# A change to a kernel

A Trainium2 kernel in raw Bass. Each change is traced through the code before it is run; then its result is given, and at the end why.

## The inputs

The reference program's inputs, by name, type and shape:

~~~text
x: float32 [64, 64, 128]
ctx_1024: float32 [64, 64, 128]
itok_BxS2_0_2047: int32 [64, 64]
mask_BxSxS2_bf1: bool [64, 64, 64]
g_xattn: float32 [4]
g_ffn: float32 [4]
L0_xattn_Wq: float32 [128, 128]
L0_xattn_bq: float32 [128]
L0_xattn_Wk: float32 [128, 128]
L0_xattn_bk: float32 [128]
L0_xattn_Wv: float32 [128, 128]
L0_xattn_bv: float32 [128]
L0_xattn_Wo: float32 [128, 128]
L0_xattn_bo: float32 [128]
L0_ffn_w_gate: int32 [384, 128]
L0_ffn_w_up: int32 [384, 128]
L0_ffn_w_down: int32 [128, 384]
L1_xattn_Wk: float32 [128, 128]
L1_xattn_bk: float32 [128]
L1_xattn_Wq: float32 [128, 128]
L1_xattn_bq: float32 [128]
L1_xattn_Wv: float32 [128, 128]
L1_xattn_bv: float32 [128]
L1_xattn_Wo: float32 [128, 128]
L1_xattn_bo: float32 [128]
L1_ffn_router_w: float32 [128, 8]
L1_ffn_router_b: float32 [8]
L1_ffn_w1: float32 [8, 128, 256]
L1_ffn_w2: float32 [8, 128, 256]
L1_ffn_w3: float32 [8, 256, 128]
L2_xattn_W_q: float32 [128, 128]
L2_xattn_b_q: float32 [128]
L2_xattn_W_k: float32 [128, 128]
L2_xattn_b_k: float32 [128]
L2_xattn_W_v: float32 [128, 128]
L2_xattn_b_v: float32 [128]
L2_xattn_W_o: float32 [128, 128]
L2_xattn_b_o: float32 [128]
L2_ffn_w_fc: float32 [512, 128]
L2_ffn_b_fc: float32 [512]
L2_ffn_w_proj: float32 [128, 512]
L2_ffn_b_proj: float32 [128]
L3_xattn_Wq: float32 [128, 128]
L3_xattn_bq: float32 [128]
L3_xattn_Wk: float32 [128, 128]
L3_xattn_bk: float32 [128]
L3_xattn_Wv: float32 [128, 128]
L3_xattn_bv: float32 [128]
L3_xattn_Wo: float32 [128, 128]
L3_xattn_bo: float32 [128]
L3_ffn_gate_w: float32 [512, 128]
L3_ffn_up_w: float32 [512, 128]
L3_ffn_down_w: float32 [128, 512]
L3_ffn_s_in: float32 [1]
L3_ffn_s_in_down: float32 [1]
~~~

## The kernel

This version passes the check below. Parts that the changes do not touch are left out, as marked.

~~~python
from contextlib import ExitStack
import concourse.bass as bass
from concourse import mybir
F32 = mybir.dt.float32
BF16 = mybir.dt.bfloat16
I32 = mybir.dt.int32
U32 = mybir.dt.uint32
U8 = mybir.dt.uint8
ALU = mybir.AluOpType
ACT = mybir.ActivationFunctionType
AX = mybir.AxisListType
P = 128
B, S, D = 64, 64, 128
T = B * S // P
NS = 2
IT = T // NS
H, HD = 16, 8
RG, HL = 4, 4
VW = HD + 1
SCALE = HD ** -0.5
MASKED = 2.0 ** 100
F0, F0C = 384, 3
E, CAP, EH = 8, 1024, 256
HALF = CAP // 2
SLOTS = E * CAP
F2 = 512
Q32, Q16 = 32, 16
XW, QW = NS * D, NS * (D + F2)
QMAX = 3 * F2
EXPONENT = 0x7F800000
WARM_UP = 16
STAGES = 8
LN_AFTER = {0: 0, 1: 1, 2: 2, 4: 3, 5: 4, 6: 5}
C_ID, C_TRI, C_ONE, C_DUP, C_CAUSAL = 0, 128, 256, 384, 512
C_PAR, C_PAIR, C_REV, C_EPS, C_HALF = 576, 578, 580, 588, 590
C_SIX = 591
C_END = 593
def flamingo(nc, x_d, ctx_d, mask_d, gx_d, gf_d, attn_d, f0_d, moe_d, f2_d, f3_d, const_d, out_d):
    def attention_order(eng, half):
        half(0, 0, 0, None, None, None)
        half(1, 0, 1, 0, None, None)
        half(0, 1, 1, 0, 0, None)
        with eng.Fori(0, IT - 2) as j:
            half(1, j + 1, j + 2, j + 1, j, j)
            half(0, j + 2, j + 2, j + 1, j + 1, j)
        half(1, IT - 1, None, IT - 1, IT - 2, IT - 2)
        half(0, None, None, IT - 1, IT - 1, IT - 2)
        half(1, None, None, None, IT - 1, IT - 1)
        half(0, None, None, None, None, IT - 1)
    def ffn_order(eng, half):
        half(1, 0, None, None)
        half(0, 0, 0, None)
        with eng.Fori(0, IT - 1) as j:
            half(1, j + 1, j, j)
            half(0, j + 1, j + 1, j)
        half(1, None, IT - 1, IT - 1)
        half(0, None, None, IT - 1)
    def pair_order(eng, step):
        step(0, 0, None, None, None)
        step(1, 1, None, 0, None)
        step(2, 2, 0, 1, None)
        with eng.Fori(0, IT - 3) as j:
            step(j + 3, j + 3, j + 1, j + 2, j)
        step(IT, None, IT - 2, IT - 1, IT - 3)
        step(IT + 1, None, IT - 1, None, IT - 2)
        step(IT + 2, None, None, None, IT - 1)
    with ExitStack() as stack:
        def sb(name, shape, dt=F32):
            return stack.enter_context(nc.sbuf_tensor(name, shape, dt))
        def sem(name):
            return stack.enter_context(nc.semaphore(name))
        def sems(name):
            return [sem(f"{name}{s}") for s in range(NS)]
        slots_d = [nc.dram_tensor(f"slots{k}", [SLOTS, D], F32, kind="Internal").ap() for k in range(2)]
        eo_d = nc.dram_tensor("expert_out", [SLOTS, D], F32, kind="Internal").ap()
        cst = sb("cst", [P, C_END])
        ident, tri, ones = cst[:, C_ID:C_ID + P], cst[:, C_TRI:C_TRI + P], cst[:, C_ONE:C_ONE + P]
        one_row = cst[0:1, C_ONE:C_ONE + P]
        parity = cst[:, C_PAR:C_PAR + 2]
        pair = cst[:, C_PAIR:C_PAIR + 2]
        rev = cst[:, C_REV:C_REV + E]
        eps2 = cst[:, C_EPS:C_EPS + 2]
        neg_half = cst[:, C_HALF:C_HALF + 1]
        six, twelve = cst[:, C_SIX:C_SIX + 1], cst[:, C_SIX + 1:C_SIX + 2]
        ident_b = sb("ident_b", [P, P], BF16)
        dup_b = sb("dup_b", [S, P], BF16)
# ... lines 87 to 108 left out
        w0T = sb("w0T", [P, 3, F0C, P])
        tg0_127 = sb("tg0_127", [P, 1])
        rw = sb("rw", [D, E])
        rb = sb("rb", [1, E])
# ... lines 113 to 139 left out
        oT = [sb(f"oT{s}", [D, P]) for s in range(NS)]
        gate = [sb(f"gate{s}", [P, F2]) for s in range(NS)]
        hid = [sb(f"hid{s}", [P, F2]) for s in range(NS)]
        xqT = [sb(f"xqT{s}", [D, P], BF16) for s in range(NS)]
        hqT = [sb(f"hqT{s}", [P, F2], BF16) for s in range(NS)]
# ... lines 145 to 155 left out
        hid_in = [q_in[:, XW + s * F2:XW + (s + 1) * F2] for s in range(NS)]
        sc_all = sb("sc_all", [P, T * E])
        r_a = sb("r_a", [P, T * E])
        oh = sb("oh", [P, 2, T * E])
# ... lines 160 to 172 left out
        ga = [[sm[s][:, k * HALF:(k + 1) * HALF] for k in range(2)] for s in range(NS)]
        us, gg = pr, hid
        gT = [q_r[:, s * HALF:(s + 1) * HALF] for s in range(NS)]
        ps = stack.enter_context(nc.psum_tensor("ps", [P, 8, 512], F32))
        def bank(s, n):
            return ps[:, 4 * s + n, :]
        def bank_b(s, n):
            return ps[:, 4 * s + n, :].bitcast(BF16)
# ... lines 181 to 188 left out
        stats0, mv0 = sem("stats0"), sem("mv0")
        xn_ready, xnT_psum, xnT_ready, y_ready, x_done = (sems(n) for n in ("xn_ready", "xnT_psum", "xnT_ready", "y_ready", "x_done"))
        stats_ready, aggr_ready, mv_ready, rstd_ready = (sems(n) for n in ("stats_ready", "aggr_ready", "mv_ready", "rstd_ready"))
        x_biased = sems("x_biased")
        ctxt_ready, kv_psum, kv_ready, q_psum, qbd_ready = (sems(n) for n in ("ctxt_ready", "kv_psum", "kv_ready", "q_psum", "qbd_ready"))
        s_psum, rowmax_ready, sm_ready, smT_psum, p_ready = (sems(n) for n in ("s_psum", "rowmax_ready", "sm_ready", "smT_psum", "p_ready"))
        o_psum, rden_ready, o_ready, oT_psum, oT_ready = (sems(n) for n in ("o_psum", "rden_ready", "o_ready", "oT_psum", "oT_ready"))
        gu_psum, gate_ready, h0_ready = (sems(n) for n in ("gu_psum", "gate_ready", "h0_ready"))
        h_psum, hid_ready, hqT_psum, hqT_ready = (sems(n) for n in ("h_psum", "hid_ready", "hqT_psum", "hqT_ready"))
        quant_step, quotients, clip_step, clipped, q_ready = (sems(n) for n in (
# ... lines 199 to 207 left out
        GG = 4
# ... lines 209 to 213 left out
        def _(sp):
# ... lines 215 to 239 left out
            def load_weights(p, e):
                for n in range(2):
                    sp.dma_start(ew[p][:, n, :], moe_d[2 + n].rearrange("e d h -> d e h")[:, bass.ds(e, 1), :].rearrange("d e h -> d (e h)")
                                 ).then_inc(ew_in[p], 16)
                sp.dma_start(ew[p][:, 2, :].rearrange("p (c d) -> p c d", d=D),
                             moe_d[4].rearrange("e (c p) d -> p (e c) d", p=P)[:, bass.ds(2 * e, 2), :]).then_inc(ew_in[p], 16)
            def load_slots(s, e):
                for k in range(2):
                    sp.dma_start(ga[s][k].rearrange("p (c d) -> p c d", d=D),
                                 slots_d[k].rearrange("(n p) d -> p n d", p=P)[:, bass.ds(8 * e + 4 * s, 4), :]).then_inc(slots_in[s], 16)
            def store_eo(s, e):
                sp.wait_ge(eo_ready[s], e + 2)
                sp.dma_start(eo_d.rearrange("(n p) d -> p n d", p=P)[:, bass.ds(8 * e + 4 * s, 4), :],
                             eo_sb[:, bass.ds((2 * e + s) * HALF, HALF)].rearrange("p (c d) -> p c d", d=D)).then_inc(eo_stored[s], 16)
            for p in range(2):
                load_weights(p, p)
# ... lines 256 to 258 left out
            def expert(e, p, more_slots, more_weights):
                if more_slots:
                    for s in range(NS):
                        sp.wait_ge(gT_psum[s], e + 1)
                        load_slots(s, e + 1)
                if more_weights:
                    for s in range(NS):
                        sp.wait_ge(eo_psum[s], e + 1)
                    load_weights(p, e + 2)
                for s in range(NS):
                    store_eo(s, e)
            with sp.Fori(0, E // 2 - 1) as j:
                for p in range(2):
                    expert(2 * j + p, p, True, True)
            expert(E - 2, 0, True, False)
            expert(E - 1, 1, False, False)
            with sp.Fori(0, IT) as i:
                for s in range(NS):
                    t = i * NS + s
                    sp.wait_ge(x_done[s], IT * 7 + i + 1)
                    sp.dma_start(out_d.rearrange("b s d -> (b s) d").rearrange("(t p) d -> p t d", p=P)[:, bass.ds(t, 1), :],
                                 x_sb[:, bass.ds(t * D, D)].rearrange("p (a d) -> p a d", a=1)).then_inc(out_done, 16)
            sp.wait_ge(out_done, 16 * T)
        @block.tensor
        def _(pe):
# ... lines 284 to 314 left out
            def warm_up(to):
                for _ in range(WARM_UP):
                    nc.tensor.matmul(to, ident_b[:, :], wT[:, 0, :], start=True, stop=True)
            def turn_xn(k, i, s):
                pe.wait_ge(xn_ready[s], IT * k + i + 1)
                nc.tensor.transpose(bank(s, 0)[:, 0:P], xn[s][:, :], ident).then_inc(xnT_psum[s], 1)
            def attention(l):
                k = 2 * l
                def half(x, new, ahead, other, old, oldest):
                    y = 1 - x
                    if old is not None:
                        pe.wait_ge(p_ready[x], IT * l + old + 1)
                    if new is not None:
                        turn_xn(k, new, x)
                        pe.wait_ge(ctxt_ready[x], IT * l + new + 1)
                        nc.tensor.matmul(bank(x, 1)[:, 0:P], wk[l][:, :], ctxt[x][:, :, 0, :], start=True, stop=True)
                        for b in range(2):
                            twice = ctxt[x][:, b, :, :].rearrange("d r q -> d (r q)")
                            last = nc.tensor.matmul(bank(x, 1)[:, (1 + b) * P:(2 + b) * P], twice, wv[l][:, :], start=True, stop=True)
                        last.then_inc(kv_psum[x], 1)
                        pe.wait_ge(xnT_ready[x], IT * k + new + 1)
                        nc.tensor.matmul(bank(x, 0)[:, P:2 * P], wq[l][:, :], xnT[x][:, :], start=True, stop=True).then_inc(q_psum[x], 1)
                    if old is not None:
                        if oldest is None:
                            warm_up(bank(x, 2))
                        for b in range(2):
                            for r in range(RG):
                                heads = vbd[x][:, b * H * VW + r * 4 * VW:b * H * VW + (r + 1) * 4 * VW].rearrange("p (a h w) -> p a h w", a=2, h=2)
                                dst = bank(x, 2)[b * S:(b + 1) * S, r * 4 * VW:(r + 1) * 4 * VW].rearrange("p (a h w) -> p a h w", a=2, h=2)
                                probs = pr[x][:, b, r * P:(r + 1) * P].rearrange("p (q h) -> p h q", h=2)
                                for h2 in range(2):
                                    last = nc.tensor.matmul(dst[:, :, h2, :], probs[:, h2, :], heads[:, :, h2, :], start=True, stop=True,
                                                            skip_group_check=True)
                        last.then_inc(o_psum[x], 1)
                    if other is not None:
                        pe.wait_ge(sm_ready[y], IT * l + other + 1)
                        for b in range(2):
                            for r in range(RG):
                                c = (2 * r + b) * P
                                last = nc.tensor.transpose(bank(y, b)[:, r * P:(r + 1) * P], sm[y][:, c:c + P], ident)
                        last.then_inc(smT_psum[y], 1)
                    if old is not None:
                        pe.wait_ge(o_ready[x], IT * l + old + 1)
                        nc.tensor.transpose(bank(y, 3)[:, 0:P], o_sb[x][:, :], ident).then_inc(oT_psum[x], 1)
                    if new is not None:
                        pe.wait_ge(qbd_ready[x], IT * l + new + 1)
                        pe.wait_ge(kv_ready[x], IT * l + new + 1)
                        if oldest is not None:
                            pe.wait_ge(x_done[y], IT * k + oldest + 1)
                        for b in range(2):
                            for r in range(RG):
                                if b == 0 and l == 1:
                                    lowered = amask[:, bass.ds((new * NS + x) * 2 * S, 2 * S)].rearrange("q (b k) -> q b k", b=2).unsqueeze(2).broadcast_to([S, 2, 2, S])
                                    nc.tensor.matmul(bank(x, r)[:, 0:4 * S], dup_b[:, :], lowered, start=True, stop=False, skip_group_check=True)
                                rows = slice(32 * r, 32 * r + 32)
                                last = nc.tensor.matmul(bank(x, r)[:, 2 * b * S:(2 * b + 2) * S],
                                                        qbd[x][rows, b * S:(b + 1) * S, :].rearrange("d q h -> d (q h)"),
                                                        kT[x][rows, :, b * S:(b + 1) * S], start=(l != 1), stop=True, skip_group_check=True,
                                                        tile_position=(32 * r, 0))
                        last.then_inc(s_psum[x], 1)
                    if old is not None:
                        pe.wait_ge(oT_ready[x], IT * l + old + 1)
                        nc.tensor.matmul(bank(y, 3)[:, P:2 * P], oT[x][:, :], wo[l][:, :], start=True, stop=True).then_inc(y_ready[x], 1)
                attention_order(pe, half)
            attention(0)
            def ffn0(x, ahead, now, last_one):
                y = 1 - x
                if ahead is not None:
                    turn_xn(1, ahead, y)
                if now is not None:
                    if last_one is None:
                        warm_up(bank(x, 3))
                    pe.wait_ge(xnT_ready[x], IT * 1 + now + 1)
                    for n in range(2):
                        for c in range(F0C):
                            last = nc.tensor.matmul(bank(x, 1 + n)[:, c * P:(c + 1) * P], w0T[:, n, c, :], xnT[x][:, :], start=True, stop=True)
                    last.then_inc(gu_psum[x], 1)
                if last_one is not None:
                    pe.wait_ge(h0_ready[y], last_one + 1)
                    for c in range(F0C):
                        last = nc.tensor.matmul(bank(y, 3)[:, P:2 * P], hid[y][:, c * P:(c + 1) * P], w0T[:, 2, c, :], start=(c == 0), stop=(c == F0C - 1))
                    last.then_inc(y_ready[y], 1)
            ffn_order(pe, ffn0)
            attention(1)
            def router(x, ahead, now, last_one):
                if ahead is not None:
                    turn_xn(3, ahead, 1 - x)
                if now is not None:
                    pe.wait_ge(xnT_ready[x], IT * 3 + now + 1)
                    nc.tensor.matmul(bank(x, 3)[:, 0:E], xnT[x][:, :], rw[:, :], start=True, stop=False)
                    nc.tensor.matmul(bank(x, 3)[:, 0:E], one_row, rb[:, :], start=False, stop=True).then_inc(y_ready[x], 1)
            ffn_order(pe, router)
            pe.wait_ge(oh_ready, 2)
            for k in range(2):
                nc.tensor.matmul(ps[:, 0, k * T * E:(k + 1) * T * E], tri, oh[:, k, :], start=True, stop=True)
                last = nc.tensor.matmul(ps[:, 1, k * T * E:(k + 1) * T * E], ones, oh[:, k, :], start=True, stop=True)
            last.then_inc(count_psum, 1)
            pe.wait_ge(rows_ready, 1)
            warm_up(ps[:, 7, :])
            with pe.Fori(0, E // 2) as j:
                for p in range(2):
                    e = 2 * j + p
                    for s in range(NS):
                        pe.wait_ge(g_ready[s], e + 1)
                        for c in range(4):
                            last = nc.tensor.transpose(bank(s, 0)[:, c * P:(c + 1) * P], gg[s][:, c * P:(c + 1) * P], ident)
                        last.then_inc(gT_psum[s], 1)
                    pe.wait_ge(ew_in[p], 48 * (j + 1))
                    for s in range(NS):
                        pe.wait_ge(gT_ready[s], e + 1)
                        pe.wait_ge(eo_ready[s], e + 1)
                        for c in range(2):
                            nc.tensor.matmul(bank(s, (1, 3)[c]), ew[p][:, 1, c * P:(c + 1) * P], gT[s], start=True, stop=True)
                            nc.tensor.matmul(bank(s, (2, 0)[c]), ew[p][:, 0, c * P:(c + 1) * P], gT[s], start=True, stop=True
                                             ).then_inc(uv_psum[s], 1)
                    for s in range(NS):
                        pe.wait_ge(hT_ready[s], 2 * e + 2)
                        for q in range(4):
                            for c in range(2):
# ... lines 434 to 439 left out
            def blockwise(k, wide, down):
                f = k // 7
                def step(c, x, h, px, ph):
                    if px is None and ph is None:
                        return
                    pe.wait_ge(q_ready[f], c)
                    for s in range(NS):
                        if px is not None:
                            last = nc.tensor.transpose(bank_b(s, 0)[:, 0:P], xq[s], ident_b[:, :])
                            last.then_inc(xnT_psum[s], 1)
                        if ph is not None:
                            for n in range(4):
                                last = nc.tensor.transpose(bank_b(s, 0)[:, P + n * P:P + (n + 1) * P], hq[s][:, n * P:(n + 1) * P], ident_b[:, :])
                            last.then_inc(hqT_psum[s], 1)
                    if px is not None:
                        for s in range(NS):
                            pe.wait_ge(xnT_ready[s], IT * k + px + 1)
                            if f == 0 and h is not None:
                                pe.wait_ge(hid_ready[s], h + 1)
                            for n, w in enumerate(wide):
                                last = nc.tensor.matmul(bank(s, 1 + n), xqT[s][:, :], wT[:, w, :], start=True, stop=(f == 1))
                            if f == 0:
                                last = nc.tensor.matmul(bank(s, 1), ones_b[0:3, :], bias3[:, 0:F2], start=False, stop=True)
                            last.then_inc(h_psum[s], 1)
                    if ph is not None:
                        for s in range(NS):
                            pe.wait_ge(hqT_ready[s], IT * f + ph + 1)
                            pe.wait_ge(x_done[s], IT * k + ph)
                            for n in range(4):
                                last = nc.tensor.matmul(bank(s, 3)[:, P:2 * P], hqT[s][:, n * P:(n + 1) * P], wT[:, down, n * P:(n + 1) * P],
                                                        start=(n == 0), stop=(n == 3 and f == 1))
                            if f == 0:
                                last = nc.tensor.matmul(bank(s, 3)[:, P:2 * P], ones_b[0:3, :], bias3[:, F2:F2 + D], start=False, stop=True)
                            last.then_inc(y_ready[s], 1)
                pair_order(pe, step)
            blockwise(5, (0,), 1)
# ... lines 476 to 478 left out
        def _(act):
# ... lines 480 to 495 left out
            def empty_xnT(k, i, s):
                act.wait_ge(xnT_psum[s], IT * k + i + 1)
                nc.scalar.activation(xnT[s][:, :], bank(s, 0)[:, 0:P], ACT.Copy).then_inc(xnT_ready[s], 1)
            def attention(l):
                k = 2 * l
                def half(x, new, ahead, other, old, oldest):
                    y = 1 - x
                    if new is not None:
                        empty_xnT(k, new, x)
                        act.wait_ge(kv_psum[x], IT * l + new + 1)
                        for a in range(2):
                            nc.scalar.activation(kT[x][:, a, :], bank(x, 1)[:, 0:P], ACT.Identity, scale=pair[:, a:a + 1], bias=bkp[l][:, a:a + 1])
                        if old is not None:
                            act.wait_ge(o_psum[x], IT * l + old + 1)
                        for a in range(2):
                            part = slice(a * S, (a + 1) * S)
                            dst = vbd[x][part, :].rearrange("p (r a h w) -> p a r h w", a=2, h=2, w=VW)[:, a, :, :, 0:HD]
                            src = bank(x, 1)[part, P:3 * P].rearrange("p (r a h w) -> p a r h w", a=2, h=2, w=HD)[:, a, :, :, :]
                            last = nc.scalar.activation(dst, src, ACT.Copy)
                        last.then_inc(kv_ready[x], 1)
                    if other is not None:
                        act.wait_ge(smT_psum[y], IT * l + other + 1)
                        nc.scalar.activation(pr[y][:, :, :], ps[:, 4 * y:4 * y + 2, :], ACT.Exp, scale=SCALE).then_inc(p_ready[y], 1)
                    if old is not None:
                        act.wait_ge(oT_psum[x], IT * l + old + 1)
                        nc.scalar.activation(oT[x][:, :], bank(y, 3)[:, 0:P], ACT.Copy).then_inc(oT_ready[x], 1)
                attention_order(act, half)
            def load_table(func):
                nc.scalar.activation(g_sb[:, 0:1], tg[:, 0:1], func)
            act.wait_ge(dve_prep, 3)
            attention(0)
            def ffn0(x, ahead, now, last_one):
                if ahead is not None:
                    empty_xnT(1, ahead, 1 - x)
                if now is not None:
                    act.wait_ge(gu_psum[x], now + 1)
                    nc.scalar.activation(gate[x][:, 0:F0], bank(x, 1)[:, 0:F0], ACT.Silu, scale=1.0 / 127.0).then_inc(gate_ready[x], 1)
            load_table(ACT.Silu)
            ffn_order(act, ffn0)
            load_table(ACT.Exp)
            attention(1)
            def router(x, ahead, now, last_one):
                if ahead is not None:
                    empty_xnT(3, ahead, 1 - x)
            ffn_order(act, router)
            act.wait_ge(e_ready, 1)
            nc.scalar.activation(ge[:, 0, :], ge[:, 1, :], ACT.Exp).then_inc(e_ready, 1)
            load_table(ACT.Gelu_apprx_tanh)
            with act.Fori(0, E) as e:
                for s in range(NS):
                    act.wait_ge(gT_psum[s], e + 1)
                    nc.scalar.activation(gT[s], bank(s, 0), ACT.Copy).then_inc(gT_ready[s], 1)
                for s in range(NS):
                    for c in range(2):
                        act.wait_ge(uv_psum[s], 2 * e + c + 1)
                        nc.scalar.activation(us[s][:, c, :], bank(s, (1, 3)[c]), ACT.Copy).then_inc(us_ready[s], 1)
                for s in range(NS):
                    for c in range(2):
                        act.wait_ge(hm_ready[s], 2 * e + c + 1)
                        nc.scalar.activation(hT[s][:, c, :], us[s][:, c, :], ACT.Gelu_apprx_tanh).then_inc(hT_ready[s], 1)
            load_table(ACT.Exp)
            attention(2)
            def blockwise(k):
                f = k // 7
                def step(c, x, h, px, ph):
                    for s in range(NS):
                        if ph is not None:
                            act.wait_ge(hqT_psum[s], IT * f + ph + 1)
                        if px is not None:
                            act.wait_ge(xnT_psum[s], IT * k + px + 1)
                            nc.scalar.activation(xqT[s][:, :], bank_b(s, 0)[:, 0:P], ACT.Copy).then_inc(xnT_ready[s], 1)
                    for s in range(NS):
                        if ph is not None:
                            nc.scalar.activation(hqT[s][:, :], bank_b(s, 0)[:, P:P + F2], ACT.Copy).then_inc(hqT_ready[s], 1)
                    for s in range(NS):
                        if px is not None and f == 0:
                            act.wait_ge(quotients[f], c + 1)
                            act.wait_ge(h_psum[s], px + 1)
                            nc.scalar.activation(hid_in[s], bank(s, 1), ACT.Gelu).then_inc(hid_ready[s], 1)
                        if px is not None and f == 1:
                            act.wait_ge(h_psum[s], IT + px + 1)
                            nc.scalar.activation(gate[s][:, :], bank(s, 1), ACT.Silu, scale=unscale[:, 0:1]).then_inc(gate_ready[s], 1)
                    if f == 1 and (x is not None or h is not None):
                        r = q_r[:, 0 if x is not None else XW:QW if h is not None else XW]
                        act.wait_ge(quotients[f], c + 1)
                        nc.scalar.activation(r, r, ACT.Relu, scale=-1.0, bias=six).then_inc(clip_step[f], 1)
                        act.wait_ge(clip_step[f], c + 1)
                        nc.scalar.activation(r, r, ACT.Relu, scale=-1.0, bias=twelve).then_inc(clipped[f], 1)
# ... lines 584 to 591 left out
        def _(pool):
# ... lines 593 to 601 left out
            pool.wait_ge(dve_prep, 2)
            nc.gpsimd.partition_all_reduce(w_amax[:, :], w_max[:, :], P, bass.bass_isa.ReduceOp.max).then_inc(wamax_ready, 1)
            pool.wait_ge(mv0, T)
            nc.gpsimd.tensor_tensor(rstd_all[:, :], mv_all[:, :].rearrange("p (t c) -> p c t", c=2)[:, 1, :],
                                    neg_half.broadcast_to([P, T]), ALU.pow).then_inc(rstd_first, 1)
            pool.wait_ge(ctxT_ready, T // 4)
            def lay_context(s, t):
                src = ctxT[:, bass.ds(t * P, P)].rearrange("d (b q) -> d b q", b=2).unsqueeze(2).broadcast_to([D, 2, 2, S])
                nc.gpsimd.tensor_copy(ctxt[s][:, :, :, :], src).then_inc(ctxt_ready[s], 1)
            nc.gpsimd.tensor_copy(ctxT[:, T * P:(T + NS) * P], ctxT[:, 0:NS * P]).then_inc(pool_prep, 1)
            for s in range(NS):
                lay_context(s, s)
            pool.wait_ge(pool_prep, NS + 2 * NS + 1)
            def rstd(k, i, s):
                t = i * NS + s
                pool.wait_ge(mv_ready[s], IT * LN_AFTER[k] + i + 1)
                nc.gpsimd.tensor_tensor(rstd_all[:, bass.ds(t, 1)], mv_all[:, bass.ds(2 * t + 1, 1)], neg_half, ALU.pow).then_inc(rstd_ready[s], 1)
            def attention(l):
                def half(x, new, ahead, other, old, oldest):
                    if new is not None:
                        xt = x_sb[:, bass.ds((new * NS + x) * D, D)]
                        pool.wait_ge(xn_ready[x], IT * 2 * l + new + 1)
                        nc.gpsimd.tensor_tensor(xt, xt, y_bias_b[l][:, :], ALU.add).then_inc(x_biased[x], 1)
                        pool.wait_ge(kv_psum[x], IT * l + new + 1)
                        lay_context(x, new * NS + NS + x)
                    if oldest is not None:
                        rstd(2 * l, oldest, 1 - x)
                def half_without_rstd(x, new, ahead, other, old, oldest):
                    half(x, new, ahead, other, old, None)
                attention_order(pool, half if 2 * l in LN_AFTER else half_without_rstd)
            pool.wait_ge(dve_prep, 3)
            attention(0)
            def after_ffn(k):
                def half(x, ahead, now, last_one):
                    if last_one is not None:
                        rstd(k, last_one, 1 - x)
                return half
            ffn_order(pool, after_ffn(1))
            attention(1)
            pool.wait_ge(rows_ready, 1)
            pool.wait_ge(xn_kept, T)
            pool.wait_ge(zero_done, 16 * 8)
            for k in range(2):
                for t in range(T):
                    nc.gpsimd.indirect_dma_start(
                        slots_d[k], bass.IndirectOffsetOnAxis(ap=row_s[:, k, t:t + 1].bitcast(U32), axis=0),
                        xn_all[:, t * D:(t + 1) * D], None, bounds_check=SLOTS - 1, oob_is_err=False).then_inc(sent, 16)
            with pool.Fori(0, E) as e:
                for s in range(NS):
                    pool.wait_ge(slots_in[s], 32 * (e + 1))
                    nc.gpsimd.tensor_tensor(gg[s][:, :], ga[s][0], ga[s][1], ALU.add).then_inc(g_ready[s], 1)
            for s in range(NS):
                pool.wait_ge(eo_stored[s], 16 * E)
            for t in range(T):
                for k in range(2):
                    nc.gpsimd.indirect_dma_start(
                        got[:, k, t, :], None, eo_d, bass.IndirectOffsetOnAxis(ap=row_g[:, k, t:t + 1].bitcast(U32), axis=0),
                        bounds_check=SLOTS - 1, oob_is_err=False).then_inc(got_in[t // GG], 16)
            pool.wait_ge(mv0, 2 * T)
            nc.gpsimd.tensor_tensor(rstd_all[:, :], mv_all[:, :].rearrange("p (t c) -> p c t", c=2)[:, 1, :],
                                    neg_half.broadcast_to([P, T]), ALU.pow).then_inc(rstd_moe, 1)
            attention(2)
            def after_pair(c, x, h, px, ph):
                if ph is not None:
                    for s in range(NS):
                        rstd(5, ph, s)
            pair_order(pool, after_pair)
            attention(3)
        @block.vector
        def _(dve):
            v = nc.vector
            prep = [0]
            def then(ins):
                prep[0] += 1
                ins.then_inc(prep_step, 1)
                dve.wait_ge(prep_step, prep[0])
# ... lines 678 to 685 left out
            dve.wait_ge(x_in, 16)
            with dve.Fori(0, T) as t:
                v.bn_stats(bst[0][:, :], x_sb[:, bass.ds(t * D, D)]).then_inc(stats0, 1)
                dve.drain()
                v.bn_aggr(mv[0][:, :], bst[0][:, :]).then_inc(stats0, 1)
                dve.wait_ge(stats0, 2 * t + 2)
                v.tensor_tensor(mv_all[:, bass.ds(2 * t, 2)], mv[0][:, :], eps2, ALU.add).then_inc(mv0, 1)
            def counted(sem, base):
                count = [0]
                def link(ins):
                    count[0] += 1
                    ins.then_inc(sem, 1)
                    dve.wait_ge(sem, base + count[0])
                return link
            def blocks(a, width):
                return a.rearrange("p (n w) -> p n w", w=width)
            def over(a, width):
                return a.unsqueeze(2).broadcast_to([P, a.shape[1], width])
            BLOCK_STEPS, BLOCK_WEIGHT_STEPS = 3, 4
            def block_exponents(src, c, link):
                link(v.tensor_reduce(c, blocks(src, Q32), AX.X, ALU.max, apply_absolute_value=True))
                link(v.tensor_scalar(c.bitcast(I32), c.bitcast(I32), EXPONENT, None, ALU.bitwise_and))
                link(v.tensor_scalar(c, c, 2.0 ** -126, None, ALU.max))
            def block_lift(src, r, c):
                return v.scalar_tensor_tensor(blocks(r, Q32), over(c, Q32), 1.5 * 2.0 ** 20, blocks(src, Q32), ALU.mult, ALU.add)
            def block_lower(r, dst, c):
                return v.scalar_tensor_tensor(blocks(dst, Q32), over(c, Q32), -1.5 * 2.0 ** 20, blocks(r, Q32), ALU.mult, ALU.add)
            FP4_STEPS, FP4_WEIGHT_STEPS = 14, 16
            def fp4_scales(nb, gs, link):
                sc, c, sc8, inv = (q_s[:, n, nb] for n in range(4))
                link(v.scalar_tensor_tensor(sc, sc, 1.0 / 6.0, gs, ALU.mult, ALU.mult))
                link(v.tensor_scalar(sc, sc, 448.0, None, ALU.min))
                link(v.tensor_scalar(c.bitcast(I32), sc.bitcast(I32), EXPONENT, None, ALU.bitwise_and))
                link(v.tensor_scalar(c, c, 2.0 ** -6, None, ALU.max))
                link(v.scalar_tensor_tensor(sc, c, 1.5 * 2.0 ** 20, sc, ALU.mult, ALU.add))
                link(v.scalar_tensor_tensor(sc8, c, -1.5 * 2.0 ** 20, sc, ALU.mult, ALU.add))
                link(v.tensor_scalar(inv, sc8, 2.0 ** -9, None, ALU.max))
                link(v.reciprocal(inv, inv))
                link(v.scalar_tensor_tensor(inv, inv, 1.0 + 2.0 ** -22, gs, ALU.mult, ALU.mult))
            def fp4_quotients(src, r, m, inv, link):
                link(v.tensor_tensor(blocks(r, Q16), blocks(src, Q16), over(inv, Q16), ALU.mult))
                link(v.tensor_scalar(m.bitcast(I32), r.bitcast(I32), EXPONENT, None, ALU.bitwise_and))
                link(v.tensor_scalar(m, m, 1.0, None, ALU.max))
                link(v.scalar_tensor_tensor(r, m, 1.5 * 2.0 ** 22, r, ALU.mult, ALU.add))
            def fp4_round(r, m):
                return v.scalar_tensor_tensor(r, m, -1.5 * 2.0 ** 22, r, ALU.mult, ALU.add)
# ... lines 732 to 737 left out
            dve.wait_ge(wamax_ready, 1)
            then(v.reciprocal(s_w[:, :], w_amax[:, :]))
            then(v.tensor_scalar(s_w[:, :], s_w[:, :], 448.0 * 6.0, None, ALU.mult))
            nb = slice(0, QMAX // Q16)
            w3, w3_q = (a[:, 2:5, :].rearrange("p n d -> p (n d)") for a in (w_blk, w_q))
            link = counted(quant_step[1], 0)
            dve.wait_ge(wq_ready, 1)
            then(v.tensor_copy(blocks(gs_w[:, :], F2 // Q16), over(s_w[:, :], F2 // Q16)))
            link(v.tensor_reduce(q_s[:, 0, nb], blocks(w3, Q16), AX.X, ALU.max, apply_absolute_value=True))
            fp4_scales(nb, gs_w[:, :], link)
# ... lines 748 to 752 left out
            v.tensor_copy(gscale[:, XW // Q16:], s_io[:, 1:2].broadcast_to([P, (QW - XW) // Q16]))
            then(v.tensor_scalar(unscale[:, 0:2], s_w[:, 0:2], s_io[:, 0:1], None, ALU.mult))
            then(v.tensor_scalar(unscale[:, 2:3], s_w[:, 2:3], s_io[:, 1:2], None, ALU.mult))
            then(v.reciprocal(unscale[:, :], unscale[:, :]))
            dve.wait_ge(act_prep, 1)
            then(v.tensor_scalar(unscale[:, 2:3], unscale[:, 2:3], tg[:, 7:8], None, ALU.mult))
            v.tensor_scalar(tg0_127[:, :], tg[:, 4:5], 1.0 / 127.0, None, ALU.mult)
            then(v.tensor_copy(brow_h[:, :], brow[:, :]))
            then(v.tensor_tensor(brow[:, :], brow[:, :], brow_h[:, :], ALU.subtract))
            then(v.tensor_copy(brow_m[:, :], brow[:, :]))
            then(v.tensor_tensor(brow_l[:, :], brow[:, :], brow_m[:, :], ALU.subtract))
            then(v.tensor_scalar(bias3[:, :], brow_h[:, :], ident[0:3, 0:1], None, ALU.mult))
            then(v.scalar_tensor_tensor(bias3[:, :], brow_m[:, :], ident[0:3, 1:2], bias3[:, :], ALU.mult, ALU.add))
            then(v.scalar_tensor_tensor(bias3[:, :], brow_l[:, :], ident[0:3, 2:3], bias3[:, :], ALU.mult, ALU.add))
            dve.wait_ge(mask_in, 16)
            dve.wait_ge(ctxT_ready, T // 4)
            causal = cst[0:S, C_CAUSAL:C_CAUSAL + S].unsqueeze(1).broadcast_to([S, B, S])
            then(v.tensor_tensor(amask_f.rearrange("q (b k) -> q b k", k=S), amask_u8[:, :].rearrange("q (b k) -> q b k", k=S), causal, ALU.mult))
            then(v.tensor_scalar(amask[:, :], amask_f, -1.0, MASKED, ALU.add, ALU.mult))
            dve.wait_ge(pe_prep, 2)
            for l in range(4):
# ... lines 774 to 778 left out
            for n in range(3):
                last = v.tensor_copy(w0T[:, n, :, :].rearrange("p c d -> p (c d)"), ps[:, 3 + n, 0:F0])
            last.then_inc(dve_prep, 1)
            dve.wait_ge(dve_prep, 3)
            def norm(k, i, s, to=None):
                t = i * NS + s
                if k == 0:
                    dve.wait_ge(rstd_first, 1)
                elif k == 4:
                    dve.wait_ge(rstd_moe, 1)
                else:
                    dve.wait_ge(rstd_ready[s], IT * LN_AFTER[k - 1] + i + 1)
                mean, rs = mv_all[:, bass.ds(2 * t, 1)], rstd_all[:, bass.ds(t, 1)]
                v.tensor_scalar(xn[s][:, :] if to is None else to, x_sb[:, bass.ds(t * D, D)], mean, rs, ALU.subtract, ALU.mult).then_inc(xn_ready[s], 1)
                if k == 3:
                    v.tensor_scalar(xn_all[:, bass.ds(t * D, D)], x_sb[:, bass.ds(t * D, D)], mean, rs, ALU.subtract, ALU.mult).then_inc(xn_kept, 1)
            def residual(k, i, s, gain, through):
                t = i * NS + s
                xt = x_sb[:, bass.ds(t * D, D)]
                dve.wait_ge(y_ready[s], IT * k + i + 1)
                v.scalar_tensor_tensor(xt, bank(through, 3)[:, P:2 * P], gain, xt, ALU.mult, ALU.add).then_inc(x_done[s], 1)
            def statistics(k, i, s):
                if k not in LN_AFTER:
                    return
                t = i * NS + s
                n = IT * LN_AFTER[k] + i + 1
                dve.drain()
                v.bn_stats(bst[s][:, :], x_sb[:, bass.ds(t * D, D)]).then_inc(stats_ready[s], 1)
                dve.drain()
                v.bn_aggr(mv[s][:, :], bst[s][:, :]).then_inc(aggr_ready[s], 1)
                dve.wait_ge(aggr_ready[s], n)
                v.tensor_tensor(mv_all[:, bass.ds(2 * t, 2)], mv[s][:, :], eps2, ALU.add).then_inc(mv_ready[s], 1)
            def attention(l):
                k = 2 * l
                def half(x, new, ahead, other, old, oldest):
                    y = 1 - x
                    if new is not None:
                        dve.wait_ge(q_psum[x], IT * l + new + 1)
                        v.scalar_tensor_tensor(qbd[x][:, :, :], bank(x, 0)[:, P:2 * P].unsqueeze(2).broadcast_to([D, P, 2]), bq[l][:, :],
                                               parity.unsqueeze(1).broadcast_to([D, P, 2]), ALU.add, ALU.mult).then_inc(qbd_ready[x], 1)
                    if old is not None:
                        n = IT * l + old + 1
                        dve.wait_ge(o_psum[x], n)
                        o3 = bank(x, 2)[:, 0:H * VW].rearrange("p (h w) -> p h w", w=VW)
                        v.reciprocal(rden[x][:, :], o3[:, :, HD]).then_inc(rden_ready[x], 1)
                        dve.wait_ge(rden_ready[x], n)
                        v.tensor_tensor(o_sb[x][:, :].rearrange("p (h w) -> p h w", w=HD), o3[:, :, 0:HD],
                                        rden[x][:, :].unsqueeze(2).broadcast_to([P, H, HD]), ALU.mult).then_inc(o_ready[x], 1)
                    if oldest is not None:
                        dve.wait_ge(x_biased[y], IT * l + oldest + 1)
                        residual(k, oldest, y, tg[:, l:l + 1], x)
                        statistics(k, oldest, y)
                    if ahead is not None:
                        norm(k, ahead, y)
                    if new is not None:
                        n = IT * l + new + 1
                        dve.wait_ge(s_psum[x], n)
                        sc = ps[:, 4 * x:4 * x + 4, 0:4 * S].rearrange("p r (g k) -> p r g k", k=S)
                        v.tensor_reduce(rowmax[x][:, :].rearrange("p (r g) -> p r g", r=RG), sc, AX.X, ALU.max).then_inc(rowmax_ready[x], 1)
                        dve.wait_ge(rowmax_ready[x], n)
                        v.tensor_tensor(sm[x][:, :].rearrange("p (r g k) -> p r g k", r=RG, k=S), sc,
                                        rowmax[x][:, :].rearrange("p (r g) -> p r g", r=RG).unsqueeze(3).broadcast_to([P, RG, 4, S]),
                                        ALU.subtract).then_inc(sm_ready[x], 1)
                norm(k, 0, 0)
                attention_order(dve, half)
            attention(0)
            def ffn0(x, ahead, now, last_one):
                y = 1 - x
                if ahead is not None:
                    norm(1, ahead, y)
                if last_one is not None:
                    residual(1, last_one, y, tg0_127[:, :], y)
                    statistics(1, last_one, y)
                if now is not None:
                    dve.wait_ge(gate_ready[x], now + 1)
                    v.scalar_tensor_tensor(hid[x][:, 0:F0], bank(x, 2)[:, 0:F0], 1.0 / 127.0, gate[x][:, 0:F0], ALU.mult, ALU.mult).then_inc(h0_ready[x], 1)
            ffn_order(dve, ffn0)
            attention(1)
            def router(x, ahead, now, last_one):
                if ahead is not None:
                    norm(3, ahead, 1 - x)
                if now is not None:
                    dve.wait_ge(y_ready[x], IT * 3 + now + 1)
                    v.tensor_copy(sc_all[:, bass.ds((now * NS + x) * E, E)], bank(x, 3)[:, 0:E]).then_inc(x_done[x], 1)
            ffn_order(dve, router)
            for s in range(NS):
                dve.wait_ge(x_done[s], IT * 4)
            steps = [0]
            def link(ins):
                steps[0] += 1
                ins.then_inc(route_step, 1)
                dve.wait_ge(route_step, steps[0])
            def te(a):
                return a.rearrange("p (t e) -> p t e", e=E)
            def over_e(a):
                return a.unsqueeze(2).broadcast_to([P, T, E])
            rev3 = rev.unsqueeze(1).broadcast_to([P, T, E])
            for k in range(2):
                link(v.tensor_reduce(m_k[:, k, :], te(sc_all[:, :]), AX.X, ALU.max))
                link(v.tensor_tensor(te(r_a[:, :]), te(sc_all[:, :]), over_e(m_k[:, k, :]), ALU.is_equal))
                link(v.tensor_tensor(te(r_a[:, :]), te(r_a[:, :]), rev3, ALU.mult))
                link(v.tensor_reduce(r_k[:, k, :], te(r_a[:, :]), AX.X, ALU.max))
                v.tensor_tensor(te(oh[:, k, :]), rev3, over_e(r_k[:, k, :]), ALU.is_equal).then_inc(oh_ready, 1)
                dve.wait_ge(oh_ready, k + 1)
                if k == 0:
                    link(v.scalar_tensor_tensor(sc_all[:, :], oh[:, 0, :], -3.0e38, sc_all[:, :], ALU.mult, ALU.add))
            v.tensor_tensor(ge[:, 1, :], m_k[:, 1, :], m_k[:, 0, :], ALU.subtract).then_inc(e_ready, 1)
            dve.wait_ge(count_psum, 1)
            tot_ps = ps[:, 1, :].rearrange("p (k n) -> p k n", k=2)
            link(v.tensor_copy(tot[:, :, :], tot_ps))
            link(v.tensor_copy(pre[0][:, :, :], tot[:, :, :]))
            cur, stride = 0, 1
            while stride < T:
# ... lines 892 to 916 left out
            for s in range(NS):
                dve.sem_inc(eo_ready[s], 1)
            with dve.Fori(0, E) as e:
                for s in range(NS):
                    for c in range(2):
                        dve.wait_ge(us_ready[s], 2 * e + c + 1)
                        v.tensor_tensor(us[s][:, c, :], bank(s, (2, 0)[c]), us[s][:, c, :], ALU.mult).then_inc(hm_ready[s], 1)
                for s in range(NS):
                    dve.wait_ge(eo_psum[s], e + 1)
                    v.tensor_copy(eo_sb[:, bass.ds((e * 2 + s) * HALF, HALF)], bank(s, 1)).then_inc(eo_ready[s], 1)
            dve.wait_ge(rows_ready, 1)
            m = 0
# ... lines 929 to 946 left out
            def ffn2(c, x, h, px, ph):
                span = slice(0 if x is not None else XW, QW if h is not None else XW)
                for s in range(NS):
                    if x is not None:
                        norm(5, x, s, q_in[:, s * D:(s + 1) * D])
                        dve.wait_ge(xn_ready[s], IT * 5 + x + 1)
                    if h is not None:
                        dve.wait_ge(hid_ready[s], h + 1)
                if x is not None or h is not None:
# ... lines 956 to 962 left out
                    elif px is not None:
                        dve.wait_ge(xnT_psum[NS - 1], IT * 5 + px + 1)
                    block_lower(q_r[:, span], q_out[:, span], e).then_inc(q_ready[0], 1)
                if ph is not None:
                    for s in range(NS):
                        residual(5, ph, s, tg[:, 6:7], s)
                        statistics(5, ph, s)
            pair_order(dve, ffn2)
            attention(3)
            def ffn3(c, x, h, px, ph):
# ... lines 973 to 975 left out
                if x is not None:
                    for s in range(NS):
                        norm(7, x, s, q_in[:, s * D:(s + 1) * D])
                        dve.wait_ge(xn_ready[s], IT * 7 + x + 1)
                if h is not None:
                    for s in range(NS):
                        dve.wait_ge(gate_ready[s], IT + h + 1)
                        v.scalar_tensor_tensor(hid_in[s], bank(s, 2), unscale[:, 1:2], gate[s][:, :], ALU.mult, ALU.mult).then_inc(hid_ready[s], 1)
                        dve.wait_ge(hid_ready[s], IT + h + 1)
                if quantises:
# ... lines 986 to 996 left out
                if ph is not None:
                    for s in range(NS):
                        residual(7, ph, s, unscale[:, 2:3], s)
            pair_order(dve, ffn3)
_ATTN = [[f"L{l}_xattn_{n}" for n in (
# ... lines 1002 to 1004 left out
_MOE = ["L1_ffn_router_w", "L1_ffn_router_b", "L1_ffn_w1", "L1_ffn_w2", "L1_ffn_w3"]
_F2 = ["L2_ffn_w_fc", "L2_ffn_b_fc", "L2_ffn_w_proj", "L2_ffn_b_proj"]
_F3 = ["L3_ffn_gate_w", "L3_ffn_up_w", "L3_ffn_down_w", "L3_ffn_s_in", "L3_ffn_s_in_down"]
_OUT = (64, 64, 128)
def _constants():
    import numpy as np
    c = np.zeros((P, C_END), np.float32)
    p = np.arange(P)
# ... lines 1013 to 1024 left out
def kernel(**inputs):
    import numpy as np
    import concourse.bacc as bacc
    from concourse.bass_utils import run_bass_kernel_spmd
    nc = bacc.Bacc("TRN2", target_bir_lowering=False, num_devices=1)
    arrays = {}
    def give(name, a):
        a = np.ascontiguousarray(a)
        if a.dtype == np.bool_:
            a = a.view(np.uint8)
        arrays[f"in_{name}"] = a
        return nc.dram_tensor(f"in_{name}", a.shape, mybir.dt.from_np(a.dtype), kind="ExternalInput").ap()
    def group(names):
        return [give(n, inputs[n]) for n in names]
# ... lines 1039 to 1042 left out
    out = nc.dram_tensor("out", _OUT, F32, kind="ExternalOutput").ap()
# ... lines 1044 to 1047 left out
~~~

## The check

Each version is built for the chip and then run in the instruction-level simulator with its race detector on. The run must end, and the outputs must be finite and agree with the reference within bounds. A version can fail by a data race, a semaphore race, a deadlock, NaN or inf, wrong values, a read of memory that it has not written, or a refusal by the build. The simulator fills memory that was never written with NaN and refuses most reads of bytes that still belong to an earlier tile.

## Change 1, to the kernel above

~~~diff
--- before.py
+++ after.py
@@ -48,13 +48,17 @@
         half(1, None, None, None, IT - 1, IT - 1)
         half(0, None, None, None, None, IT - 1)
     def ffn_order(eng, half):
-        half(1, 0, None, None)
-        half(0, 0, 0, None)
-        with eng.Fori(0, IT - 1) as j:
-            half(1, j + 1, j, j)
-            half(0, j + 1, j + 1, j)
-        half(1, None, IT - 1, IT - 1)
-        half(0, None, None, IT - 1)
+        half(0, 0, None, None, None, None)
+        half(1, 0, 0, None, None, None)
+        half(0, 1, 0, 0, None, None)
+        half(1, 1, 1, 0, 0, None)
+        with eng.Fori(0, IT - 2) as j:
+            half(0, j + 2, j + 1, j + 1, j, j)
+            half(1, j + 2, j + 2, j + 1, j + 1, j)
+        half(0, None, IT - 1, IT - 1, IT - 2, IT - 2)
+        half(1, None, None, IT - 1, IT - 1, IT - 2)
+        half(0, None, None, None, IT - 1, IT - 1)
+        half(1, None, None, None, None, IT - 1)
     def pair_order(eng, step):
         step(0, 0, None, None, None)
         step(1, 1, None, 0, None)
@@ -377,7 +381,7 @@
                         nc.tensor.matmul(bank(y, 3)[:, P:2 * P], oT[x][:, :], wo[l][:, :], start=True, stop=True).then_inc(y_ready[x], 1)
                 attention_order(pe, half)
             attention(0)
-            def ffn0(x, ahead, now, last_one):
+            def ffn0(x, then, ahead, now, last_one, older):
                 y = 1 - x
                 if ahead is not None:
                     turn_xn(1, ahead, y)
@@ -391,16 +395,18 @@
                     last.then_inc(gu_psum[x], 1)
                 if last_one is not None:
                     pe.wait_ge(h0_ready[y], last_one + 1)
+                    pe.wait_ge(x_done[y], IT * 1 + last_one)
                     for c in range(F0C):
                         last = nc.tensor.matmul(bank(y, 3)[:, P:2 * P], hid[y][:, c * P:(c + 1) * P], w0T[:, 2, c, :], start=(c == 0), stop=(c == F0C - 1))
                     last.then_inc(y_ready[y], 1)
             ffn_order(pe, ffn0)
             attention(1)
-            def router(x, ahead, now, last_one):
+            def router(x, then, ahead, now, last_one, older):
                 if ahead is not None:
                     turn_xn(3, ahead, 1 - x)
                 if now is not None:
                     pe.wait_ge(xnT_ready[x], IT * 3 + now + 1)
+                    pe.wait_ge(x_done[x], IT * 3 + now)
                     nc.tensor.matmul(bank(x, 3)[:, 0:E], xnT[x][:, :], rw[:, :], start=True, stop=False)
                     nc.tensor.matmul(bank(x, 3)[:, 0:E], one_row, rb[:, :], start=False, stop=True).then_inc(y_ready[x], 1)
             ffn_order(pe, router)
@@ -524,7 +530,7 @@
                 nc.scalar.activation(g_sb[:, 0:1], tg[:, 0:1], func)
             act.wait_ge(dve_prep, 3)
             attention(0)
-            def ffn0(x, ahead, now, last_one):
+            def ffn0(x, then, ahead, now, last_one, older):
                 if ahead is not None:
                     empty_xnT(1, ahead, 1 - x)
                 if now is not None:
@@ -534,7 +540,7 @@
             ffn_order(act, ffn0)
             load_table(ACT.Exp)
             attention(1)
-            def router(x, ahead, now, last_one):
+            def router(x, then, ahead, now, last_one, older):
                 if ahead is not None:
                     empty_xnT(3, ahead, 1 - x)
             ffn_order(act, router)
@@ -632,9 +638,9 @@
             pool.wait_ge(dve_prep, 3)
             attention(0)
             def after_ffn(k):
-                def half(x, ahead, now, last_one):
-                    if last_one is not None:
-                        rstd(k, last_one, 1 - x)
+                def half(x, then, ahead, now, last_one, older):
+                    if older is not None:
+                        rstd(k, older, x)
                 return half
             ffn_order(pool, after_ffn(1))
             attention(1)
@@ -842,24 +848,30 @@
                 norm(k, 0, 0)
                 attention_order(dve, half)
             attention(0)
-            def ffn0(x, ahead, now, last_one):
+            def ffn0(x, then, ahead, now, last_one, older):
                 y = 1 - x
-                if ahead is not None:
-                    norm(1, ahead, y)
                 if last_one is not None:
-                    residual(1, last_one, y, tg0_127[:, :], y)
-                    statistics(1, last_one, y)
-                if now is not None:
-                    dve.wait_ge(gate_ready[x], now + 1)
-                    v.scalar_tensor_tensor(hid[x][:, 0:F0], bank(x, 2)[:, 0:F0], 1.0 / 127.0, gate[x][:, 0:F0], ALU.mult, ALU.mult).then_inc(h0_ready[x], 1)
+                    dve.wait_ge(gate_ready[y], last_one + 1)
+                    v.scalar_tensor_tensor(hid[y][:, 0:F0], bank(y, 2)[:, 0:F0], 1.0 / 127.0, gate[y][:, 0:F0], ALU.mult, ALU.mult).then_inc(h0_ready[y], 1)
+                if older is not None:
+                    residual(1, older, x, tg0_127[:, :], x)
+                if then is not None:
+                    if now is not None:
+                        dve.wait_ge(xnT_psum[x], IT * 1 + now + 1)
+                    norm(1, then, x)
+                if older is not None:
+                    statistics(1, older, x)
             ffn_order(dve, ffn0)
             attention(1)
-            def router(x, ahead, now, last_one):
-                if ahead is not None:
-                    norm(3, ahead, 1 - x)
-                if now is not None:
-                    dve.wait_ge(y_ready[x], IT * 3 + now + 1)
-                    v.tensor_copy(sc_all[:, bass.ds((now * NS + x) * E, E)], bank(x, 3)[:, 0:E]).then_inc(x_done[x], 1)
+            def router(x, then, ahead, now, last_one, older):
+                y = 1 - x
+                if last_one is not None:
+                    dve.wait_ge(y_ready[y], IT * 3 + last_one + 1)
+                    v.tensor_copy(sc_all[:, bass.ds((last_one * NS + y) * E, E)], bank(y, 3)[:, 0:E]).then_inc(x_done[y], 1)
+                if then is not None:
+                    if now is not None:
+                        dve.wait_ge(xnT_psum[x], IT * 3 + now + 1)
+                    norm(3, then, x)
             ffn_order(dve, router)
             for s in range(NS):
                 dve.wait_ge(x_done[s], IT * 4)
~~~

### Trace

1. Hunks in order.
   - `ffn_order`: callbacks gain a six-place signature `(x, then, ahead, now, last_one, older)`. There are four opening halves, `Fori(0, IT - 2)` with two halves, and four closing halves. T = 32, so IT = 16.
   - PE `ffn0`: new wait on `x_done[y]` before the down matmuls into `bank(y, 3)`.
   - PE `router`: new wait on `x_done[x]` before `bank(x, 3)[:, 0:E]`.
   - ACT `ffn0` and `router`: signatures only.
   - Pool `after_ffn`: `rstd(k, older, x)`, touching `mv_ready` and `rstd_ready`.
   - DVE `ffn0`: `hid` moves one half later, `residual` two halves after `now`, and `norm` comes earlier behind an `xnT_psum` wait. Buffers: `xn`, `hid`, `x_sb`, `mv_all`.
   - DVE `router`: the copy to `sc_all` moves one half later, with the same `norm` rule.

2. Does every slot see every tile once?
   - Opening halves: h0 norms s0 tile 0. h1 norms s1 tile 0 and turns s0 tile 0. h2 norms s0 tile 1, turns s1 tile 0, runs now s0 tile 0. h3 norms s1 tile 1, turns s0 tile 1, runs now s1 tile 0, last s0 tile 0.
   - Loop j=0: half 0 has then 2, turn s1 tile 1, now s0 tile 1, last s1 tile 0, older s0 tile 0. Half 1 has then 2, turn s0 tile 2, now s1 tile 1, last s0 tile 1, older s1 tile 0.
   - j=13: half 0 has then 15, ahead 14, now 14, last 13, older 13; half 1 has 15, 15, 14, 14, 13.
   - Tail: turn s1 15, now s0 15, last s1 14, older s0 14; then now s1 15, last s0 15, older s1 14; then last s1 15, older s0 15; then older s1 15.
   - Each role counts 16 per slot, so the semaphore totals used by later phases are kept.

3. Is `xn[x]` overwritten before PE has turned it? DVE issues `dve.wait_ge(xnT_psum[x], IT * 1 + now + 1)` and then `norm(1, then, x)`, with then = now + 1.
   - h2: 17 on slot 0, raised by h1's turn of tile 0.
   - j=5, half 1: then 7, now 6, so 23 on slot 1, raised by half 0's turn of s1 tile 6.
   - h0 and h1 carry no wait. There the previous transposes belong to attention, and DVE had already met `q_psum` and `s_psum` of those tiles, which follow them on PE. The router uses base 48 in the same form. Closed.

4. `xnT[y]` and `bank(y, 0)`: the turn of s0 tile j+2 in half 1 follows the wide matmuls of s0 tile j+1 in half 0. Those waited on `xnT_ready[0]`, so ACT had emptied the bank. The Trainium skill's TensorE page states that matmuls start and complete in program order, so `xnT_psum` also says that the matmuls have read `xnT`. Closed.

5. Can `gate[x]`, `bank(x, 1)` or `bank(x, 2)` be overwritten while DVE, now later, or ACT still reads them? PE half 0 at j=1 writes banks 1 and 2 of s0 for tile 2. Half 1 at j=0 held `pe.wait_ge(h0_ready[y], last_one + 1)` with y=0, last 1, value 2, which is the completion of `hid[0]` tile 1. That instruction read both gate and bank 2, after gate_ready, so ACT had left bank 1. For s1 the same wait stands in half 0 before half 1's `now`. ACT's next write of gate waits on `gu_psum`, behind it. Closed.

6. `hid[y]` against the down matmuls of the previous tile: DVE half 1 at j=0 writes `hid[0]` tile 1. Half 0 at j=0 ran `residual(1, 0, 0, ...)`, which waited for `y_ready[0]` at 17, the end of the down matmuls of s0 tile 0. For s1, `hid[1]` tile 1 in half 0 at j=1 follows `residual` s1 tile 0 in half 1 at j=0. Closed.

7. `bank(y, 3)`: the residual now reads later, so can the next down group reach it first? `pe.wait_ge(x_done[y], IT * 1 + last_one)`: attention 0 leaves 16, so tile 0 passes at 16 and tile 1 needs 17, the residual of tile 0. The residual increments on completion. In the router, the base is 48 after three phases of 16; tile 1 needs 49, the copy of tile 0.
   - The warm-up runs in h2 only (now 0, last None) and fills `bank(0, 3)`. Attention's last residual was s1 tile 15 through bank(0,3); it is followed by `statistics` with `dve.drain()`, then `norm(1, 0, 0)`, whose `xn_ready[0]` PE met in h1. The router's first write has the same chain after k=2. Closed.

8. Do the waits form a cycle?
   - PE h3 needs `h0_ready[0]` ≥ 1; DVE issues that first in h3, needing gate from ACT h2, which needs PE h2. DVE h2 needs only PE h1.
   - Middle, j: DVE half 0 does `hid` s1 tile j (ACT, previous half 1), then `residual` s0 j (PE down in the previous half), then the `xnT_psum[0]` wait for tile j+1 (turned in the previous half).
   - DVE half 1's wait on `xnT_psum[1]` for j+1 needs PE half 0's turn, whose `xn_ready[1]` came from DVE's previous half 1.
   - PE half 0's down waits on s1: `h0_ready[1]` from the same DVE half's first instruction, and `x_done[1]` from DVE's previous half 1. All edges go back or to an earlier instruction in the same half.
   - Tail: the last residual, s1 15, needs the down of the half before. The router's last copy, s1 15, is in the third tail half, so `x_done[s], IT * 4` is reached. No cycle.

9. Statistics: `norm` stands between `residual` and `statistics`. `statistics` begins with `dve.drain()`, so `bn_stats` does not read x_sb stale, which the Trainium skill's VectorE page warns of for unsynchronised same-engine reads. `norm` takes a different tile's columns: at j=0 it reads tile 2 while the residual wrote tile 0. `mv_all` and `rstd_all` columns are therefore distinct too. Pool's `rstd(1, older, x)` waits on `mv_ready[x]` at 16 + older + 1, matching DVE's order s0, s1, so attention 1's norm finds 17 and up.

10. Names and operands: the parameter `then` hides the helper `then(ins)` only inside `ffn0` and `router`, and neither body calls the helper. `norm`, `residual` and `statistics` do not use it either. No new instruction kind, operand or buffer appears. All printed callers of `ffn_order` (PE twice, ACT twice, Pool once, DVE twice) carry the new signature.

11. Hand-over to attention 1: `norm(2, 0, 0)` follows DVE's last residual and its drain, and PE's first turn waits for `xn_ready[0]` at 33. Pool's x addition waits on the same semaphore. After the router, PE's count matmuls wait on `oh_ready`, behind the copies. Closed.

12. Weighing: no fault was followed to a failure. The riskiest new access is the delayed residual read of `bank(x, 3)`, closed by `pe.wait_ge(x_done[y], IT * 1 + last_one)`; next is the early `norm` into `xn`, closed by the `xnT_psum` wait. The forecast is a pass, with a small remainder for a count missed in the left-out lines.

Verdict before the run: it passes the check (chance of passing: 90 in 100).

### Result

The version passed the check.

## Why change 1 passed

A near version failed with a data race:

~~~text
RaceCondition: Single-core race (core 0)
WRITE(xn0) without proper synchronization with prior op WRITE(xn0) which is DVE instruction #478, but this WRITE is only synchronized with DVE instructions through #476.
Prior Instruction I-4289 : DVE TensorScalarPtr wait:S[rstd_ready0]>=1 out=[dt.float32@xn0_set:[[128, 128], [1, 128]]] in=[dt.float32@x_sb_set:[[4096, 128], [1, 128]], dt.float32@mv_all_set:[[64, 128], [1, 1]], dt.float32@rstd_all_set:[[32, 128], [1, 1]]] op0=AluOpType.subtract reverse0=False op1=AluOpType.mult reverse1=False apply_transpose=False is_tensor_scalar_addr=False is_scalar_tensor_tensor=False is_tensor_tensor_scan=False negate_second_output=False  update:S[xn_ready0]++1
[cut]
~~~

From that version to this one:

~~~diff
--- before.py
+++ after.py
@@ -396,4 +396,5 @@
                 if last_one is not None:
                     pe.wait_ge(h0_ready[y], last_one + 1)
+                    pe.wait_ge(x_done[y], IT * 1 + last_one)
                     for c in range(F0C):
                         last = nc.tensor.matmul(bank(y, 3)[:, P:2 * P], hid[y][:, c * P:(c + 1) * P], w0T[:, 2, c, :], start=(c == 0), stop=(c == F0C - 1))
@@ -406,4 +407,5 @@
                 if now is not None:
                     pe.wait_ge(xnT_ready[x], IT * 3 + now + 1)
+                    pe.wait_ge(x_done[x], IT * 3 + now)
                     nc.tensor.matmul(bank(x, 3)[:, 0:E], xnT[x][:, :], rw[:, :], start=True, stop=False)
                     nc.tensor.matmul(bank(x, 3)[:, 0:E], one_row, rb[:, :], start=False, stop=True).then_inc(y_ready[x], 1)
@@ -855,4 +857,6 @@
                     residual(1, older, x, tg0_127[:, :], x)
                 if then is not None:
+                    if now is not None:
+                        dve.wait_ge(xnT_psum[x], IT * 1 + now + 1)
                     norm(1, then, x)
                 if older is not None:
@@ -866,4 +870,6 @@
                     v.tensor_copy(sc_all[:, bass.ds((last_one * NS + y) * E, E)], bank(y, 3)[:, 0:E]).then_inc(x_done[y], 1)
                 if then is not None:
+                    if now is not None:
+                        dve.wait_ge(xnT_psum[x], IT * 3 + now + 1)
                     norm(3, then, x)
             ffn_order(dve, router)
~~~

The easiest place to break is the reuse of `xn[x]`. The longer pipeline lets DVE issue `norm(1, then, x)` before any gate or residual wait for that slot's previous tile has been met. In the old order, `gate_ready[x]` in `ffn0` and `y_ready[x]` in the router stood between two norms of a slot, and both lie behind the transpose.

What now holds is `dve.wait_ge(xnT_psum[x], IT * 1 + now + 1)`. In the third half it asks for 17 on slot 0. PE raises that only after `pe.wait_ge(xn_ready[s], IT * k + i + 1)` and its transpose of `xn[0]`, so the earlier write and its read are both complete. The router has the same line with base 48.

The near version lacks these lines. Its message names I-4289, waiting on `rstd_ready0` for 1 and writing `xn0`. That is `norm(1, 0, 0)`, since `IT * LN_AFTER[0] + 0 + 1` is 1. The second write is likely `norm(1, 1, 0)`; its text is cut. The rule comes from the message: a later DVE write must be synchronised with the earlier one, and queue order did not count. The PE read of `xn[0]` was equally unguarded there (not run, as the checker stopped at the write pair).

On a chip. No chip run of this version is shown, and a pass in the simulator leaves that open.

The trace in hindsight. The forecast was right. Step 3 decided it: it found the `xnT_psum` wait with 17 and 23 and the right turns. It asked only about PE's read, while the message names the two DVE writes; the same wait orders both.

Step 8 is false in "DVE h2 needs only PE h1": `norm(1, 1, 0)` also waits on `rstd_ready[0]` for 2, raised by Pool in attention 0. That adds no cycle.

The pass settles, in the simulator, the deadlock question of step 8.

To carry over. When a software pipeline is deepened so that a producer refills a buffer earlier, check that the refill waits on a semaphore that the buffer's last reader raises or that lies behind that reader, since the waits that used to stand between two refills on the same engine may have moved behind the refill.
